# A change to a kernel

A Trainium2 kernel in raw Bass. Each change is traced through the code before it is run; then its result is given, and at the end why.

## The inputs

From the reference program:

~~~python
kernel_name = 'mk_macaron_d1_jaxref_r8_6b4119'
~~~

The reference program's inputs, by name, type and shape:

~~~text
L0_attn_x: float32 [4, 512, 128]
L0_attn_Wq: float32 [64, 64]
L0_attn_Wk: float32 [64, 64]
L0_attn_Wv: float32 [64, 64]
L0_attn_Wo: float32 [128, 64]
L0_attn_bo: float32 [128]
L0_ffn_Wq: float32 [128, 128]
L0_ffn_Wk_c: float32 [128, 32]
L0_ffn_Wv_c: float32 [128, 32]
L0_ffn_Wk: float32 [32, 128]
L0_ffn_Wv: float32 [32, 128]
L0_ffn_Wo: float32 [128, 128]
L0_ffn_W_shared_in: float32 [128, 512]
L0_ffn_W_shared_out: float32 [256, 128]
L0_ffn_W1_shared: float32 [128, 512]
L0_ffn_W2_experts: float32 [8, 256, 128]
L0_ffn_Wg_gate: float32 [128, 2]
L0_ffn_We_gate: float32 [128, 8]
L0_ffn_group_bias: float32 [2]
L0_ffn_expert_bias: float32 [8]
L0_ffn_norm1_w: float32 [128]
L0_ffn_norm2_w: float32 [128]
~~~

## The kernel

This version passes the check below. Parts that the changes do not touch are left out, as marked.

~~~python
from contextlib import ExitStack
import concourse.bass as bass
from concourse import mybir
import numpy as np
F32 = mybir.dt.float32
BF16 = mybir.dt.bfloat16
ALU = mybir.AluOpType
ACT = mybir.ActivationFunctionType
AX = mybir.AxisListType
B, S, C = 4, 512, 128
TT = S // 128
H = 16
HH = H // 2
G4 = H // 4
LAYERS = 3
UNITS = LAYERS * B
E_GRP, EPG = 2, 4
E = E_GRP * EPG
HID = 256
DC = 32
LN_EPS, RMS_EPS = 1e-5, 1e-6
PARTS = 3
COL = 32
VW = 9
ONE_COL = 8
AUG_RING = 3
MAX_RING, EXP_RING = 3, 2
TILES = H * TT
VECTOR_SPLITS = {0}
MAX_LATE = 6
P_RING = 2
def is_ffn(u):
    return u // B != 1
def ffn_index(u):
    return u if u < B else (B if u < 2 * B else u - B)
def before(u):
    return u - 1 if is_ffn(u - 1) else u - 1 - B
def head_dim(u):
    return C // H if is_ffn(u) else C // 2 // H
def product_rows(u):
    return head_dim(u) * PARTS * PARTS
def stack_dmas(u):
    return 2 * PARTS * PARTS + 1 + (product_rows(u) < product_rows(0))
class Banks:
    def __init__(self):
        self.uses = [0, 0]
        self.last = 1
    def one(self):
        self.last ^= 1
        self.uses[self.last] += 1
        return [(self.last, self.uses[self.last] - 1)]
    def two(self):
        return self.one() + self.one()
def prep_steps(u):
    return [(1, ("norm_stats", u)), (3, ("norm_apply", u)), (5, ("x_transpose", u)), (7, ("qk_project", u, 0)),
            (7, ("qk_split", u, 0)), (9, ("v_project", u)), (12, ("qk_project", u, 1)), (12, ("qk_split", u, 1)),
            (16, ("stack", u, 0)), (20, ("stack", u, 1))]
def post_steps(u):
    steps = [(t // 2, ("heads_out", u, t)) for t in range(TT)]
    steps += [(3, ("heads_transpose", u)), (4, ("out_project", u))]
    if not is_ffn(u):
        return steps + [(4, ("unit_out", u))]
    steps += [(5, ("rms_stats", u, 0)), (7, ("rms_apply1", u)), (9, ("x1_transpose", u)), (11, ("logits", u))]
    steps += [(11 + 2 * c, ("mlp_up", u, c)) for c in range(4)]
    steps += [(12 + k, ("router", u, k)) for k in range(8)]
    steps += [(19, ("shared_out", u))]
    steps += [(20 + 2 * t + half, ("expert", u, t, half)) for t in range(TT) for half in range(2)]
    steps += [(29, ("rms_stats", u, 1)), (30, ("rms_apply2", u)), (31, ("unit_out", u))]
    return steps
ONE_BANK = {"x_transpose", "qk_project", "v_project", "heads_transpose", "out_project", "x1_transpose", "logits", "shared_out",
            "expert", "max_rows", "heads_out"}
TWO_BANKS = {"mlp_up"}
def plan():
    order = []
    n_sub = 32
    first_place = -2 * n_sub
    places = [[] for _ in range((UNITS + 4) * n_sub)]
    def put(place, *step):
        places[place - first_place].append(step)
    for i in range(UNITS * n_sub):
        for m in range(2 * (i % n_sub), 2 * (i % n_sub) + 2):
            put(i, "exp_scores", i // n_sub, m // 4, m % 4)
    for u in range(UNITS):
        start = (u - 1) * n_sub + MAX_LATE
        for m in range(TILES):
            put(start + m // 2, "max_scores", u, m // TT, m % TT)
        for half in range(2):
            put(start + n_sub // 2 * (half + 1) - 1, "max_parts", u, half)
            put(start + n_sub // 2 * (half + 1) + (1, 4)[half], "max_rows", u, half)
        for s in range(n_sub // 2):
            late = u * n_sub + min(2 * s + 2, n_sub - 1)
            put(late, "weigh_v", u, s)
            if s % TT == TT - 1:
                put(late, "heads_evacuate", u, s // TT)
    for t in range(-2, UNITS + 1):
        side = []
        if 0 <= t - 1:
            side += post_steps(t - 1)
        if t + 2 < UNITS:
            side += prep_steps(t + 2)
        for place, step in side:
            put(t * n_sub + place, *step)
    order = [step for place in places for step in place]
    banks = Banks()
    out = []
    for step in order:
        name, u = step[0], step[1]
        if name in TWO_BANKS:
            use = banks.two()
        elif name in ONE_BANK:
            use = banks.one()
        else:
            use = []
        out.append((name, u, step[2:], use))
    return out
def macaron(nc, x, w, out):
    steps = plan()
    with ExitStack() as ctx:
        def sb(name, shape, dt=F32):
            return ctx.enter_context(nc.sbuf_tensor(name, shape, dt))
        def sem(name):
            return ctx.enter_context(nc.semaphore(name))
        X = sb("X", [128, B, TT, C])
        src = sb("src", [128, B, TT, C])
        xT = sb("xT", [128, S])
        rope_c = sb("rope_c", [128, S])
# ... lines 127 to 139 left out
        denom = sb("denom", [128, TT, H])
        attn = sb("attn", [128, TT, C])
        attnT = sb("attnT", [128, S])
        squares = sb("squares", [128, TT, C], BF16)
        sums = sb("sums", [128, 2, TT])
        mean_var = sb("mean_var", [128, TT, 2])
        stats = sb("stats", [128, TT, 6])
        var_eps = sb("var_eps", [128, TT])
        rstd = sb("rstd", [128, TT])
        rms = sb("rms", [128, 2, TT])
        rms_in = sb("rms_in", [128, TT])
        x1T = sb("x1T", [128, S])
        tanh = sb("tanh", [128, S])
        hidden = sb("hidden", [128, 4, S])
        prod = sb("prod", [128, 2, EPG, C])
        logit = sb("logit", [128, TT, E_GRP + E])
        g_diff = sb("g_diff", [128, TT, 1])
        second = sb("second", [128, TT, 1])
        first = sb("first", [128, TT, 1])
        g_sign = sb("g_sign", [128, TT, 1])
        e_in = sb("e_in", [128, TT, EPG])
        e_tmp = sb("e_tmp", [128, TT, EPG])
        e_max = sb("e_max", [128, TT, 1])
        z = sb("z", [128, TT, EPG + 1])
        ez = sb("ez", [128, TT, EPG + 1])
        e_sum = sb("e_sum", [128, TT, 1])
        g_den = sb("g_den", [128, TT, 1])
# ... lines 167 to 171 left out
        gate = sb("gate", [128, TT, E])
# ... lines 173 to 195 left out
        ps_max = ctx.enter_context(nc.psum_tensor("ps_max", [128, MAX_RING, S], F32))
        ps_exp = ctx.enter_context(nc.psum_tensor("ps_exp", [128, EXP_RING, S], F32))
        ps_out = ctx.enter_context(nc.psum_tensor("ps_out", [128, S], F32))
        ps = ctx.enter_context(nc.psum_tensor("ps", [128, 2, S], F32))
        scratch = nc.dram_tensor("qk_parts", [2, 2, PARTS, C, S], BF16, kind="Internal").ap()
        scratch_max = nc.dram_tensor("max_parts_rows", [2, PARTS, HH, S], BF16, kind="Internal").ap()
        early_loaded = sem("early_loaded")
        late_loaded = sem("late_loaded")
        x_loaded = sem("x_loaded")
        fused_done = sem("fused_done")
        fused_copied = sem("fused_copied")
        ones_set = sem("ones_set")
        aug_cleared = sem("aug_cleared")
        identb_set = sem("identb_set")
        x0_loaded = sem("x0_loaded")
        pool_seq = sem("pool_seq")
        dve_seq = sem("dve_seq")
        bank_full = [sem("bank_full0"), sem("bank_full1")]
        bank_free = [sem("bank_free0"), sem("bank_free1")]
        stats_done = sem("stats_done")
        rstd_done = sem("rstd_done")
        src_done = sem("src_done")
        part_done = sem("part_done")
        parts_stored = [sem("q_parts_stored"), sem("k_parts_stored")]
        aug_loaded = [sem(f"aug_loaded{i}") for i in range(AUG_RING)]
        max_full = sem("max_full")
        max_done = sem("max_done")
        max_split = sem("max_split")
        maxT_stored = sem("maxT_stored")
        max_loaded = [sem("max_loaded0"), sem("max_loaded1")]
        exp_full = sem("exp_full")
        exp_done = sem("exp_done")
# ... lines 228 to 235 left out
        tanh_done = sem("tanh_done")
        expert_added = sem("expert_added")
# ... lines 238 to 260 left out
        EARLY, LATE = 16 * len(early), 16 * len(late)
        scale = float(np.float32(1) / np.sqrt(np.float32(C // H)))
        uses = {(name, u, *args): use for name, u, args, use in steps}
        def pe_done(engine, *step):
            i, n = uses[step][-1]
            engine.wait_ge(bank_full[i], n + 1)
        def stacked(engine, u):
            engine.wait_ge(aug_loaded[u % AUG_RING], 16 * sum(stack_dmas(v) for v in range(u % AUG_RING, u + 1, AUG_RING)))
        def taken(engine, *step):
            for i, n in uses[step]:
                engine.wait_ge(bank_free[i], n + 1)
        block = ctx.enter_context(nc.Block())
        def split(eng, seq, own_wait, u, qk):
            rows = H * head_dim(u)
            q = qf[0:rows, :]
            taken(eng, "qk_project", u, qk)
            if is_ffn(u):
                seq(eng.tensor_tensor(rope_s[:, :], rope_s[:, :], sinT[:, :], ALU.mult))
                own_wait()
                if u + qk:
                    eng.wait_ge(part_done, PARTS * (2 * u + qk))
                seq(eng.tensor_tensor(q, rope_c[:, :], rope_s[:, :], ALU.add))
                own_wait()
            if u:
                eng.wait_ge(parts_stored[qk], 16 * u)
            h, m, l = (parts[0:rows, qk, c, :] for c in range(PARTS))
            n = PARTS * (2 * u + qk)
            eng.tensor_copy(h, q).then_inc(part_done, 1)
            eng.wait_ge(part_done, n + 1)
            seq(eng.tensor_tensor(rest[0:rows, :], q, h, ALU.subtract))
            own_wait()
            eng.tensor_copy(m, rest[0:rows, :]).then_inc(part_done, 1)
            eng.wait_ge(part_done, n + 2)
            eng.tensor_tensor(l, rest[0:rows, :], m, ALU.subtract).then_inc(part_done, 1)
        @block.sync
        def _(sp):
            sp.dma_start(X[:, 0, :, :], x[0].rearrange("(t p) c -> p t c", p=128)).then_inc(x0_loaded, 16)
            for to, of in early[1::2]:
                sp.dma_start(to, of).then_inc(early_loaded, 16)
            for b in range(1, B):
                sp.dma_start(X[:, b, :, :], x[b].rearrange("(t p) c -> p t c", p=128)).then_inc(x_loaded, 16)
            for to, of in late:
                sp.dma_start(to, of).then_inc(late_loaded, 16)
            for name, u, args, use in steps:
                d, r, f = head_dim(u), u % AUG_RING, ffn_index(u)
                rows = H * d
                if name == "qk_split":
                    qk, = args
                    if u >= 2 and qk == 0:
                        stacked(sp, u - 2)
                    sp.wait_ge(part_done, PARTS * (2 * u + qk + 1))
                    sp.dma_start(scratch[u % 2, qk, :, 0:rows, :].rearrange("c p n -> p c n"),
                                 parts[0:rows, qk, :, :]).then_inc(parts_stored[qk], 16)
                elif name == "stack":
                    qk, = args
                    sp.wait_ge(parts_stored[qk], 16 * (u + 1))
                    if u < 2:
                        sp.wait_ge(aug_cleared, u + 1)
                    if u >= AUG_RING:
                        sp.wait_ge(exp_full, TILES * (u - AUG_RING + 1))
                    aug = (q_aug, k_aug)[qk]
                    v = scratch[u % 2, qk, :, 0:rows, :].rearrange("c (h d) n -> c d h n", d=d)
                    for s in range(PARTS * PARTS):
                        part = s % PARTS if qk else s // PARTS
                        sp.dma_start(aug[d * s:d * s + d, r, :, :], v[part]).then_inc(aug_loaded[r], 16)
                    if qk:
                        p0 = product_rows(u)
                        sp.dma_start(k_aug[p0:p0 + PARTS, r, :, :], ones_row[:, :, :].to_broadcast([PARTS, H, S]))\
                            .then_inc(aug_loaded[r], 16)
                        if p0 < product_rows(0):
                            n = product_rows(0) - p0
                            sp.dma_start(k_aug[p0 + PARTS:p0 + PARTS + n, r, :, :],
                                         k_aug[128 - n:128, r, :, :]).then_inc(aug_loaded[r], 16)
                elif name == "max_rows":
                    half, = args
                    taken(sp, "max_rows", u, half)
                    if u:
                        sp.wait_ge(max_loaded[half], 16 * u)
                    sp.dma_start(scratch_max[half].rearrange("c h n -> (c h) n"), maxT[:, :]).then_inc(maxT_stored, 16)
                    sp.wait_ge(maxT_stored, 16 * (2 * u + half + 1))
                    p0 = product_rows(u)
                    sp.dma_start(q_aug[p0:p0 + PARTS, r, half * HH:(half + 1) * HH, :],
                                 scratch_max[half]).then_inc(max_loaded[half], 16)
                elif name == "unit_out" and u // B == LAYERS - 1:
                    b = u % B
                    sp.wait_ge(x_done, u + 1)
                    sp.dma_start(out[b].rearrange("(t p) c -> p t c", p=128), X[:, b, :, :]).then_inc(stored, 16)
            sp.wait_ge(stored, 16 * B)
        @block.tensor
        def _(pe):
            def bank(use):
                i, n = use
                if n:
                    pe.wait_ge(bank_free[i], n)
                return ps[:, i, :]
            pe.wait_ge(early_loaded, EARLY)
            for i in range(2):
                pe.matmul(ps_out[:, i * C:(i + 1) * C], kcT[:, i, :], kv2[:, i, :], start=True, stop=True).then_inc(fused_done, 1)
            for name, u, args, use in steps:
                d, r, b, f, ffn = head_dim(u), u % AUG_RING, u % B, ffn_index(u), is_ffn(u)
                rows = H * d
                if name == "x_transpose":
                    pe.wait_ge(src_done, u + 1)
                    o = bank(use[0])
                    for t in range(TT):
                        mm = pe.transpose(o[0:rows, t * 128:(t + 1) * 128], src[:, b, t, 0:rows], ident[:, :])
                    mm.then_inc(bank_full[use[0][0]], 1)
                elif name == "qk_project":
                    qk, = args
# ... lines 370 to 372 left out
                    pe.matmul(bank(use[0])[0:rows, :], (wq, wk)[qk][:, :] if ffn else awq[:, qk, :], xT[0:rows, :],
                              start=True, stop=True).then_inc(bank_full[use[0][0]], 1)
                elif name == "v_project":
                    taken(pe, "x_transpose", u)
                    o = bank(use[0])
                    wv_ = wv[:, :] if ffn else awq[:, 2, :]
                    for t in range(TT):
                        mm = pe.matmul(o[:, t * rows:(t + 1) * rows], xT[0:rows, t * 128:(t + 1) * 128], wv_,
                                       start=True, stop=True)
                    mm.then_inc(bank_full[use[0][0]], 1)
                elif name == "max_scores":
                    h, qt = args
# ... lines 385 to 387 left out
                    if n >= MAX_RING:
                        pe.wait_ge(max_done, n - MAX_RING + 1)
                    pe.matmul(ps_max[:, n % MAX_RING, :], q_aug[0:k, r, h, qt * 128:(qt + 1) * 128],
                              k_aug[0:k, r, h, :], start=True, stop=True).then_inc(max_full, 1)
                elif name == "max_rows":
                    half, = args
                    pe.wait_ge(max_split, 2 * u + half + 1)
                    if u + half == 0:
                        pe.wait_ge(identb_set, 1)
                    o = bank(use[0]).bitcast(BF16)
                    for t in range(TT):
                        mm = pe.transpose(o[0:PARTS * HH, t * 128:(t + 1) * 128],
                                          max_parts[:, t, :, :].rearrange("p c h -> p (c h)"), identb[:, :])
                    mm.then_inc(bank_full[use[0][0]], 1)
                elif name == "exp_scores":
                    s, c = args
# ... lines 404 to 407 left out
                    if n >= EXP_RING:
                        pe.wait_ge(exp_done, n - EXP_RING + 1)
                    pe.matmul(ps_exp[:, n % EXP_RING, :], k_aug[:, r, h, kt * 128:(kt + 1) * 128],
                              q_aug[:, r, h, :], start=True, stop=True).then_inc(exp_full, 1)
                elif name == "weigh_v":
                    s, = args
                    g, kt, n = s // TT, s % TT, u * 16 + s
                    pe.wait_ge(exp_done, 4 * (n + 1))
                    if s == 0:
                        taken(pe, "v_project", u)
# ... lines 418 to 424 left out
                elif name == "heads_out":
# ... lines 426 to 431 left out
                    for g in range(G4):
                        mm = pe.transpose(o[:, g * 128:(g + 1) * 128], heads[:, g, t * 128:(t + 1) * 128], ident[:, :])
                    mm.then_inc(bank_full[use[0][0]], 1)
                elif name == "heads_transpose":
                    taken(pe, "heads_out", u, TT - 1)
                    o = bank(use[0])
                    for t in range(TT):
                        mm = pe.transpose(o[0:rows, t * 128:(t + 1) * 128], attn[:, t, 0:rows], ident[:, :])
                    mm.then_inc(bank_full[use[0][0]], 1)
                elif name == "out_project":
                    taken(pe, "heads_transpose", u)
                    o = bank(use[0])
                    for t in range(TT):
                        mm = pe.matmul(o[:, t * C:(t + 1) * C], attnT[0:rows, t * 128:(t + 1) * 128],
                                       wo[:, :] if ffn else awo[:, :], start=True, stop=True)
                    mm.then_inc(bank_full[use[0][0]], 1)
                elif name == "x1_transpose":
                    pe.wait_ge(x1_done, f + 1)
                    o = bank(use[0])
                    for t in range(TT):
                        mm = pe.transpose(o[:, t * 128:(t + 1) * 128], src[:, b, t, :], ident[:, :])
                    mm.then_inc(bank_full[use[0][0]], 1)
                elif name == "logits":
                    taken(pe, "x1_transpose", u)
                    o, n = bank(use[0]), E_GRP + E
                    for t in range(TT):
                        mm = pe.matmul(o[:, t * n:(t + 1) * n], x1T[:, t * 128:(t + 1) * 128], w_gate[:, :],
                                       start=True, stop=True)
                    mm.then_inc(bank_full[use[0][0]], 1)
                elif name == "mlp_up":
                    c, = args
                    taken(pe, "x1_transpose", u)
                    for i in range(2):
                        c0 = i * HID + (c % 2) * 128
                        pe.matmul(bank(use[i]), w_in[:, c // 2, c0:c0 + 128], x1T[:, :], start=True, stop=True)\
                          .then_inc(bank_full[use[i][0]], 1)
                elif name == "shared_out":
                    taken(pe, "mlp_up", u, 1)
                    o = bank(use[0])
                    for t in range(TT):
                        for k in range(2):
                            mm = pe.matmul(o[:, t * C:(t + 1) * C], hidden[:, k, t * 128:(t + 1) * 128],
                                           w_out[:, k, :], start=(k == 0), stop=(k == 1))
                    mm.then_inc(bank_full[use[0][0]], 1)
                elif name == "expert":
                    t, half = args
                    taken(pe, "mlp_up", u, 3)
                    o = bank(use[0])
                    for k in range(2):
                        mm = pe.matmul(o, hidden[:, 2 + k, t * 128:(t + 1) * 128],
                                       w2[:, k, half * EPG:(half + 1) * EPG, :].rearrange("p e n -> p (e n)"),
                                       start=(k == 0), stop=(k == 1))
                    mm.then_inc(bank_full[use[0][0]], 1)
        @block.vector
        def _(dve):
            own = [0]
            def seq(ins):
                own[0] += 1
                ins.then_inc(dve_seq, 1)
            def own_wait():
                dve.wait_ge(dve_seq, own[0])
            def full(use):
                i, n = use
                dve.wait_ge(bank_full[i], n + 1)
                return ps[:, i, :]
            dve.wait_ge(x0_loaded, 16)
            for name, u, args, use in steps:
                d, r, b, f, ffn = head_dim(u), u % AUG_RING, u % B, ffn_index(u), is_ffn(u)
                rows = H * d
                if name == "norm_stats":
                    if u >= B:
                        dve.wait_ge(x_done, u - B + 1)
                    if u == 1:
                        dve.wait_ge(x_loaded, 16 * (B - 1))
                    if u:
                        dve.wait_ge(src_done, u)
                    for t in range(TT):
# ... lines 509 to 529 left out
                elif name == "qk_project" and ffn:
# ... lines 531 to 536 left out
                    dve.tensor_tensor(rope_c[:, :], o, cosT[:, :], ALU.mult)
                    dve.stream_shuffle(rope_s[:, :], o, [i ^ 1 for i in range(32)]).then_inc(bank_free[use[0][0]], 1)
                elif name == "qk_split" and u in VECTOR_SPLITS:
                    split(dve, seq, own_wait, u, *args)
                elif name == "max_scores":
# ... lines 542 to 546 left out
                    dve.tensor_reduce(maxes[:, u % 2, h // HH, qt, h % HH:h % HH + 1], ps_max[:, n % MAX_RING, :],
                                      AX.X, ALU.max).then_inc(max_done, 1)
                elif name == "heads_out":
                    t, = args
# ... lines 551 to 558 left out
                    ins = dve.tensor_tensor(attn[:, t, 0:rows].rearrange("p (h e) -> p h e", e=d), tile[:, :, 0:d],
                                            denom[:, t, :].unsqueeze(2).to_broadcast([128, H, d]), ALU.mult)
                    ins.then_inc(bank_free[use[0][0]], 1)
                elif name == "out_project":
                    o = full(use[0]).rearrange("p (t c) -> p t c", c=C)
                    if ffn:
                        ins = dve.tensor_tensor(src[:, b, :, :], o, src[:, b, :, :], ALU.add)
                        ins.then_inc(bank_free[use[0][0]], 1)
                    else:
                        ins = dve.tensor_tensor(X[:, b, :, :], o, X[:, b, :, :], ALU.add)
                        ins.then_inc(bank_free[use[0][0]], 1)
                elif name == "rms_apply1":
                    dve.wait_ge(rms_done, 2 * f + 1)
# ... lines 572 to 576 left out
                elif name == "logits":
# ... lines 578 to 580 left out
                    ins = dve.tensor_tensor(logit[:, :, :], full(use[0])[:, 0:TT * n].rearrange("p (t n) -> p t n", n=n),
                                            b_gate[:, :, :].to_broadcast([128, TT, n]), ALU.add)
                    ins.then_inc(bank_free[use[0][0]], 1)
                elif name == "router":
                    k, = args
                    if k == 1:
                        dve.wait_ge(router_pool, 4 * f + 1)
                        dve.tensor_reduce(e_max[:, :, :], e_in[:, :, :], AX.X, ALU.max).then_inc(router_dve, 1)
                    elif k == 4:
                        dve.wait_ge(router_act, f + 1)
                        dve.tensor_reduce(e_sum[:, :, :], ez[:, :, 0:EPG], AX.X, ALU.add).then_inc(router_dve, 1)
                    elif k == 6:
                        dve.wait_ge(router_pool, 4 * f + 3)
                        dve.reciprocal(e_rden[:, :, :], e_den[:, :, :]).then_inc(router_dve, 1)
                elif name == "mlp_up":
                    c, = args
                    if f:
                        pe_done(dve, *(("shared_out", before(u)) if c < 2 else ("expert", before(u), TT - 1, 1)))
                    dve.wait_ge(tanh_done, 4 * f + c + 1)
                    ins = dve.scalar_tensor_tensor(out=tanh[:, :], in0=tanh[:, :], scalar=1.0, in1=full(use[0]),
                                                   op0=ALU.add, op1=ALU.mult)
                    ins.then_inc(bank_free[use[0][0]], 1)
                    dve.wait_ge(bank_free[use[0][0]], use[0][1] + 1)
                    ins = dve.scalar_tensor_tensor(out=hidden[:, c, :], in0=tanh[:, :], scalar=0.5, in1=full(use[1]),
                                                   op0=ALU.mult, op1=ALU.mult)
                    ins.then_inc(bank_free[use[1][0]], 1)
                elif name == "shared_out":
                    dve.wait_ge(x1_done, f + 1)
                    ins = dve.tensor_tensor(src[:, b, :, :], full(use[0]).rearrange("p (t c) -> p t c", c=C),
                                            src[:, b, :, :], ALU.add)
                    ins.then_inc(bank_free[use[0][0]], 1)
                elif name == "expert":
                    t, half = args
                    n = (f * TT + t) * 2 + half
                    dve.wait_ge(router_pool, 4 * (f + 1))
                    if n >= 2:
                        dve.wait_ge(expert_added, n // 2)
                    ins = dve.tensor_tensor(prod[:, half, :, :], full(use[0]).rearrange("p (e c) -> p e c", c=C),
                                            gate[:, t, half * EPG:(half + 1) * EPG].unsqueeze(2)
                                            .to_broadcast([128, EPG, C]), ALU.mult)
                    ins.then_inc(bank_free[use[0][0]], 1)
                elif name == "rms_apply2":
                    dve.wait_ge(rms_done, 2 * f + 2)
                    dve.wait_ge(expert_added, TT * (f + 1))
                    for t in range(TT):
                        ins = dve.scalar_tensor_tensor(out=src[:, b, t, :], in0=src[:, b, t, :],
                                                       scalar=rms[:, 1, t:t + 1], in1=n2[:, :],
                                                       op0=ALU.mult, op1=ALU.mult)
                    ins.then_inc(norm_done, 1)
        @block.scalar
        def _(act):
            def full(use):
                i, n = use
                act.wait_ge(bank_full[i], n + 1)
                return ps[:, i, :]
            for to, of in early[0::2]:
                act.dma_start(to, of).then_inc(early_loaded, 16)
            act.wait_ge(early_loaded, EARLY)
            act.activation(identb[:, :], ident[:, :], ACT.Copy).then_inc(identb_set, 1)
            act.wait_ge(ones_set, 1)
            for name, u, args, use in steps:
                d, r, b, f, ffn = head_dim(u), u % AUG_RING, u % B, ffn_index(u), is_ffn(u)
                rows = H * d
                if name == "x_transpose":
                    if u:
                        pe_done(act, "v_project", u - 1)
                    ins = act.activation(xT[0:rows, :], full(use[0])[0:rows, :], ACT.Copy)
                    ins.then_inc(bank_free[use[0][0]], 1)
                elif name == "qk_project" and not ffn:
                    qk, = args
                    act.wait_ge(part_done, PARTS * (2 * u + qk))
                    ins = act.activation(qf[0:rows, :], full(use[0])[0:rows, :], ACT.Copy)
                    ins.then_inc(bank_free[use[0][0]], 1)
                elif name == "v_project":
                    if u >= AUG_RING:
                        act.wait_ge(out_done, 16 * (u - AUG_RING + 1))
                    to = v_aug[:, r, :, :].rearrange("p t (h e) -> p (t h) e", e=VW)[:, :, 0:d]
                    ins = act.activation(to, full(use[0])[:, 0:TT * rows].rearrange("p (m e) -> p m e", e=d), ACT.Copy)
                    ins.then_inc(bank_free[use[0][0]], 1)
                elif name == "max_rows":
                    half, = args
                    if u + half:
                        act.wait_ge(maxT_stored, 16 * (2 * u + half))
                    n = PARTS * HH
                    ins = act.activation(maxT[:, :], full(use[0]).bitcast(BF16)[0:n, 0:S], ACT.Copy)
                    ins.then_inc(bank_free[use[0][0]], 1)
                elif name == "exp_scores":
                    s, c = args
                    n, step = u * TILES + 4 * s + c, u * 16 + s
                    act.wait_ge(exp_full, n + 1)
                    if c == 0 and step >= P_RING:
                        act.wait_ge(out_done, step - P_RING + 1)
                    act.activation(probs[:, step % P_RING, c, :], ps_exp[:, n % EXP_RING, :], ACT.Exp,
                                   scale=scale).then_inc(exp_done, 1)
                elif name == "heads_evacuate":
                    g, = args
                    act.wait_ge(out_done, u * 16 + TT * (g + 1))
                    if u:
                        pe_done(act, "heads_out", u - 1, TT - 1)
                    act.activation(heads[:, g, :], ps_out[:, :], ACT.Copy).then_inc(heads_done, 1)
                elif name == "heads_transpose":
                    if u:
                        pe_done(act, "out_project", u - 1)
                    ins = act.activation(attnT[0:rows, :], full(use[0])[0:rows, :], ACT.Copy)
                    ins.then_inc(bank_free[use[0][0]], 1)
                elif name == "rms_stats":
                    which, = args
                    if which == 0:
                        taken(act, "out_project", u)
                    else:
                        act.wait_ge(expert_added, TT * (f + 1))
                    if f + which:
                        act.wait_ge(sums_done, 2 * f + which)
                    if f:
                        act.wait_ge(rms_done, 2 * f - 1 + which)
                    for t in range(TT):
                        ins = act.activation(squares[:, t, :], src[:, b, t, :], ACT.Square, accum_out=sums[:, which, t:t + 1])
                    ins.then_inc(sums_done, 1)
                elif name == "x1_transpose":
                    if f:
                        pe_done(act, "mlp_up", before(u), 3)
                    ins = act.activation(x1T[:, :], full(use[0]), ACT.Copy)
                    ins.then_inc(bank_free[use[0][0]], 1)
                elif name == "router" and args[0] == 3:
                    act.wait_ge(router_pool, 4 * f + 2)
                    act.activation(ez[:, :, :], z[:, :, :], ACT.Exp).then_inc(router_act, 1)
                elif name == "mlp_up":
                    c, = args
                    if f + c:
                        taken(act, "mlp_up", u if c else before(u), (c - 1) % 4)
                    act.activation(tanh[:, :], full(use[0]), ACT.Tanh, scale=0.5).then_inc(tanh_done, 1)
        @block.gpsimd
        def _(pool):
            own = [0]
            def seq(ins):
                own[0] += 1
                ins.then_inc(pool_seq, 1)
                return ins
            def own_wait():
                pool.wait_ge(pool_seq, own[0])
            seq(pool.memset(v_aug[:, :, :, :], 0.0))
            own_wait()
            seq(pool.memset(power[:, :], -0.5))
# ... lines 724 to 730 left out
            for name, u, args, use in steps:
                d, r, b, f, ffn = head_dim(u), u % AUG_RING, u % B, ffn_index(u), is_ffn(u)
                rows = H * d
                if name == "norm_stats":
# ... lines 735 to 740 left out
                    if u == 0:
                        pool.wait_ge(rstd_done, 1)
                        for places in (slice(0, 1), slice(1, AUG_RING)):
                            seq(pool.memset(k_aug[64:128, places, :, :].bitcast(F32), 0.0))
                            own_wait()
                            pool.memset(q_aug[64:128, places, :, :].bitcast(F32), 0.0).then_inc(aug_cleared, 1)
                            pool.wait_ge(aug_cleared, places.start + 1)
                elif name == "qk_split" and u not in VECTOR_SPLITS:
                    split(pool, seq, own_wait, u, *args)
                elif name == "max_parts":
                    half, = args
                    pool.wait_ge(max_done, u * TILES + TILES // 2 * (half + 1))
                    if u + half:
                        pe_done(pool, "max_rows", *((u, 0) if half else (u - 1, 1)))
# ... lines 755 to 763 left out
                    own_wait()
                    pool.tensor_scalar(l, max_rest[:, :, :], -1.0, None, ALU.mult).then_inc(max_split, 1)
                elif name == "rms_stats":
                    which, = args
# ... lines 768 to 773 left out
                elif name == "router":
                    k, = args
                    wide = [128, TT, EPG]
                    if k == 0:
# ... lines 778 to 790 left out
                        own_wait()
                        pool.tensor_tensor(e_in[:, :, :], e_in[:, :, :], e_tmp[:, :, :], ALU.add).then_inc(router_pool, 1)
                    elif k == 2:
                        pool.wait_ge(router_dve, 3 * f + 1)
# ... lines 795 to 818 left out
                        seq(pool.tensor_tensor(e_w[:, :, :], ez[:, :, 0:EPG], beaten[:, :, :], ALU.mult))
                    elif k == 7:
                        pool.wait_ge(router_dve, 3 * f + 3)
                        own_wait()
                        seq(pool.tensor_tensor(e_w[:, :, :], e_w[:, :, :], e_rden[:, :, :].to_broadcast(wide), ALU.mult))
                        own_wait()
                        if f:
                            taken(pool, "expert", before(u), TT - 1, 1)
                        seq(pool.tensor_tensor(gate[:, :, 0:EPG], e_w[:, :, :], first[:, :, :].to_broadcast(wide), ALU.mult))
                        own_wait()
                        pool.tensor_tensor(gate[:, :, EPG:], e_w[:, :, :], second[:, :, :].to_broadcast(wide), ALU.mult)\
                            .then_inc(router_pool, 1)
                elif name == "expert" and args[1] == 1:
                    t = args[0]
                    taken(pool, "expert", u, t, 0)
                    taken(pool, "expert", u, t, 1)
                    if t == 0:
                        taken(pool, "shared_out", u)
                    seq(pool.tensor_tensor(prod[:, 0, :, :], prod[:, 0, :, :], prod[:, 1, :, :], ALU.add))
                    own_wait()
                    seq(pool.tensor_tensor(prod[:, 0, 0:2, :], prod[:, 0, 0:2, :], prod[:, 0, 2:4, :], ALU.add))
                    own_wait()
                    seq(pool.tensor_tensor(src[:, b, t, :], src[:, b, t, :], prod[:, 0, 0, :], ALU.add))
                    own_wait()
                    pool.tensor_tensor(src[:, b, t, :], src[:, b, t, :], prod[:, 0, 1, :], ALU.add).then_inc(expert_added, 1)
                elif name == "unit_out":
                    if ffn:
                        pool.wait_ge(norm_done, f + 1)
                        if u >= B:
                            pool.wait_ge(x_done, u - B + 1)
                        pool.tensor_tensor(X[:, b, :, :], X[:, b, :, :], src[:, b, :, :], ALU.add).then_inc(x_done, 1)
                    else:
                        taken(pool, "out_project", u)
                        if u == B:
                            pool.wait_ge(late_loaded, LATE)
                        pool.tensor_tensor(X[:, b, :, :], X[:, b, :, :], bo[:, :, :].to_broadcast([128, TT, C]), ALU.add)\
                            .then_inc(x_done, 1)
_PLAIN = ["ffn_Wq", "ffn_Wo", "ffn_Wk", "ffn_Wv", "ffn_W_shared_in", "ffn_W1_shared", "ffn_W_shared_out",
          "ffn_W2_experts", "ffn_Wg_gate", "ffn_We_gate", "ffn_group_bias", "ffn_expert_bias", "ffn_norm1_w",
          "ffn_norm2_w", "attn_bo"]
_TURNED = ["ffn_Wk_c", "ffn_Wv_c", "attn_Wq", "attn_Wk", "attn_Wv", "attn_Wo"]
def shape_constants():
    dh = C // H
    inv = (1.0 / np.power(np.float32(10000.0), np.arange(0, dh, 2, dtype=np.float32) / np.float32(dh))).astype(np.float32)
    ang = np.arange(S, dtype=np.float32)[:, None] * inv[None, :]
    rows = (np.arange(C) % dh) // 2
    sign = np.where(np.arange(C) % 2 == 0, np.float32(-1), np.float32(1))[:, None]
    out = {"cosT": np.cos(ang).T[rows], "sinT": sign * np.sin(ang).T[rows], "ident": np.eye(128)}
    out = {k: np.ascontiguousarray(v, dtype=np.float32) for k, v in out.items()}
    return out
def kernel(**inputs):
# ... lines 870 to 879 left out
    for name, a in arrays.items():
        feed[f"in_{name}_dram"] = a
        aps[name] = nc.dram_tensor(f"in_{name}_dram", a.shape, mybir.dt.from_np(a.dtype), kind="ExternalInput").ap()
    out = nc.dram_tensor("out_0_dram", (B, S, C), F32, kind="ExternalOutput").ap()
# ... lines 884 to 887 left out
~~~

## The check

Each version is built for the chip and then run in the instruction-level simulator with its race detector on. The run must end, and the outputs must be finite and agree with the reference within bounds. A version can fail by a data race, a semaphore race, a deadlock, NaN or inf, wrong values, a read of memory that it has not written, or a refusal by the build. The simulator fills memory that was never written with NaN and refuses most reads of bytes that still belong to an earlier tile.

## Change 1, to the kernel above

~~~diff
--- before.py
+++ after.py
@@ -27,6 +27,7 @@
 MAX_RING, EXP_RING = 3, 2
 TILES = H * TT
 VECTOR_SPLITS = {0}
+VECTOR_EXPERTS = {UNITS - 1}
 MAX_LATE = 6
 P_RING = 2
 def is_ffn(u):
@@ -43,14 +44,17 @@
     return 2 * PARTS * PARTS + 1 + (product_rows(u) < product_rows(0))
 class Banks:
     def __init__(self):
-        self.uses = [0, 0]
-        self.last = 1
-    def one(self):
-        self.last ^= 1
-        self.uses[self.last] += 1
-        return [(self.last, self.uses[self.last] - 1)]
-    def two(self):
-        return self.one() + self.one()
+        self.uses = [0] * (2 + MAX_RING + EXP_RING)
+        self.order = list(range(len(self.uses)))
+    def take(self, count, free):
+        taken = []
+        for _ in range(count):
+            bank = next(i for i in self.order if i < free)
+            self.order.remove(bank)
+            self.order.append(bank)
+            self.uses[bank] += 1
+            taken.append((bank, self.uses[bank] - 1))
+        return taken
 def prep_steps(u):
     return [(1, ("norm_stats", u)), (3, ("norm_apply", u)), (5, ("x_transpose", u)), (7, ("qk_project", u, 0)),
             (7, ("qk_split", u, 0)), (9, ("v_project", u)), (12, ("qk_project", u, 1)), (12, ("qk_split", u, 1)),
@@ -100,18 +104,16 @@
             side += prep_steps(t + 2)
         for place, step in side:
             put(t * n_sub + place, *step)
-    order = [step for place in places for step in place]
     banks = Banks()
     out = []
-    for step in order:
-        name, u = step[0], step[1]
-        if name in TWO_BANKS:
-            use = banks.two()
-        elif name in ONE_BANK:
-            use = banks.one()
-        else:
-            use = []
-        out.append((name, u, step[2:], use))
+    max_end = (UNITS - 2) * n_sub + MAX_LATE + n_sub
+    exp_end = UNITS * n_sub
+    for place, steps in enumerate(places, first_place):
+        free = 2 + MAX_RING * (place >= max_end) + EXP_RING * (place >= exp_end)
+        for step in steps:
+            name, u = step[0], step[1]
+            use = banks.take(2 if name in TWO_BANKS else 1 if name in ONE_BANK else 0, free)
+            out.append((name, u, step[2:], use))
     return out
 def macaron(nc, x, w, out):
     steps = plan()
@@ -149,9 +151,8 @@
         rms = sb("rms", [128, 2, TT])
         rms_in = sb("rms_in", [128, TT])
         x1T = sb("x1T", [128, S])
-        tanh = sb("tanh", [128, S])
         hidden = sb("hidden", [128, 4, S])
-        prod = sb("prod", [128, 2, EPG, C])
+        prod = sb("prod", [128, 2, 2, EPG, C])
         logit = sb("logit", [128, TT, E_GRP + E])
         g_diff = sb("g_diff", [128, TT, 1])
         second = sb("second", [128, TT, 1])
@@ -210,8 +211,10 @@
         x0_loaded = sem("x0_loaded")
         pool_seq = sem("pool_seq")
         dve_seq = sem("dve_seq")
-        bank_full = [sem("bank_full0"), sem("bank_full1")]
-        bank_free = [sem("bank_free0"), sem("bank_free1")]
+        spare = [ps[:, i, :] for i in range(2)] + [ps_max[:, i, :] for i in range(MAX_RING)]
+        spare += [ps_exp[:, i, :] for i in range(EXP_RING)]
+        bank_full = [sem(f"bank_full{i}") for i in range(len(spare))]
+        bank_free = [sem(f"bank_free{i}") for i in range(len(spare))]
         stats_done = sem("stats_done")
         rstd_done = sem("rstd_done")
         src_done = sem("src_done")
@@ -270,6 +273,12 @@
             for i, n in uses[step]:
                 engine.wait_ge(bank_free[i], n + 1)
         block = ctx.enter_context(nc.Block())
+        def experts_added(engine, u):
+            if u in VECTOR_EXPERTS:
+                for t in range(TT):
+                    taken(engine, "expert", u, t, 1)
+            else:
+                engine.wait_ge(expert_added, TT * (ffn_index(u) + 1))
         def split(eng, seq, own_wait, u, qk):
             rows = H * head_dim(u)
             q = qf[0:rows, :]
@@ -352,7 +361,11 @@
                 i, n = use
                 if n:
                     pe.wait_ge(bank_free[i], n)
-                return ps[:, i, :]
+                elif 2 <= i < 2 + MAX_RING:
+                    pe.wait_ge(max_done, UNITS * TILES)
+                elif i >= 2:
+                    pe.wait_ge(exp_done, UNITS * TILES)
+                return spare[i]
             pe.wait_ge(early_loaded, EARLY)
             for i in range(2):
                 pe.matmul(ps_out[:, i * C:(i + 1) * C], kcT[:, i, :], kv2[:, i, :], start=True, stop=True).then_inc(fused_done, 1)
@@ -493,7 +506,7 @@
             def full(use):
                 i, n = use
                 dve.wait_ge(bank_full[i], n + 1)
-                return ps[:, i, :]
+                return spare[i]
             dve.wait_ge(x0_loaded, 16)
             for name, u, args, use in steps:
                 d, r, b, f, ffn = head_dim(u), u % AUG_RING, u % B, ffn_index(u), is_ffn(u)
@@ -594,14 +607,12 @@
                         dve.reciprocal(e_rden[:, :, :], e_den[:, :, :]).then_inc(router_dve, 1)
                 elif name == "mlp_up":
                     c, = args
-                    if f:
-                        pe_done(dve, *(("shared_out", before(u)) if c < 2 else ("expert", before(u), TT - 1, 1)))
                     dve.wait_ge(tanh_done, 4 * f + c + 1)
-                    ins = dve.scalar_tensor_tensor(out=tanh[:, :], in0=tanh[:, :], scalar=1.0, in1=full(use[0]),
+                    ins = dve.scalar_tensor_tensor(out=hidden[:, c, :], in0=hidden[:, c, :], scalar=1.0, in1=full(use[0]),
                                                    op0=ALU.add, op1=ALU.mult)
                     ins.then_inc(bank_free[use[0][0]], 1)
                     dve.wait_ge(bank_free[use[0][0]], use[0][1] + 1)
-                    ins = dve.scalar_tensor_tensor(out=hidden[:, c, :], in0=tanh[:, :], scalar=0.5, in1=full(use[1]),
+                    ins = dve.scalar_tensor_tensor(out=hidden[:, c, :], in0=hidden[:, c, :], scalar=0.5, in1=full(use[1]),
                                                    op0=ALU.mult, op1=ALU.mult)
                     ins.then_inc(bank_free[use[1][0]], 1)
                 elif name == "shared_out":
@@ -611,17 +622,30 @@
                     ins.then_inc(bank_free[use[0][0]], 1)
                 elif name == "expert":
                     t, half = args
-                    n = (f * TT + t) * 2 + half
                     dve.wait_ge(router_pool, 4 * (f + 1))
-                    if n >= 2:
-                        dve.wait_ge(expert_added, n // 2)
-                    ins = dve.tensor_tensor(prod[:, half, :, :], full(use[0]).rearrange("p (e c) -> p e c", c=C),
-                                            gate[:, t, half * EPG:(half + 1) * EPG].unsqueeze(2)
-                                            .to_broadcast([128, EPG, C]), ALU.mult)
-                    ins.then_inc(bank_free[use[0][0]], 1)
+                    o = full(use[0]).rearrange("p (e c) -> p e c", c=C)
+                    if u in VECTOR_EXPERTS:
+                        if t == half == 0:
+                            taken(dve, "shared_out", u)
+                        for e in range(EPG):
+                            ins = dve.scalar_tensor_tensor(out=src[:, b, t, :], in0=o[:, e, :],
+                                                           scalar=gate[:, t, half * EPG + e:half * EPG + e + 1],
+                                                           in1=src[:, b, t, :], op0=ALU.mult, op1=ALU.add)
+                            if e < EPG - 1:
+                                seq(ins)
+                                own_wait()
+                        ins.then_inc(bank_free[use[0][0]], 1)
+                        dve.wait_ge(bank_free[use[0][0]], use[0][1] + 1)
+                    else:
+                        n = sum(TT for v in range(u) if is_ffn(v)) + t
+                        if n >= 2 and half == 0:
+                            dve.wait_ge(expert_added, n - 1)
+                        dve.tensor_tensor(prod[:, n % 2, half, :, :], o,
+                                          gate[:, t, half * EPG:(half + 1) * EPG].unsqueeze(2)
+                                          .to_broadcast([128, EPG, C]), ALU.mult).then_inc(bank_free[use[0][0]], 1)
                 elif name == "rms_apply2":
                     dve.wait_ge(rms_done, 2 * f + 2)
-                    dve.wait_ge(expert_added, TT * (f + 1))
+                    experts_added(dve, u)
                     for t in range(TT):
                         ins = dve.scalar_tensor_tensor(out=src[:, b, t, :], in0=src[:, b, t, :],
                                                        scalar=rms[:, 1, t:t + 1], in1=n2[:, :],
@@ -632,7 +656,7 @@
             def full(use):
                 i, n = use
                 act.wait_ge(bank_full[i], n + 1)
-                return ps[:, i, :]
+                return spare[i]
             for to, of in early[0::2]:
                 act.dma_start(to, of).then_inc(early_loaded, 16)
             act.wait_ge(early_loaded, EARLY)
@@ -688,7 +712,7 @@
                     if which == 0:
                         taken(act, "out_project", u)
                     else:
-                        act.wait_ge(expert_added, TT * (f + 1))
+                        experts_added(act, u)
                     if f + which:
                         act.wait_ge(sums_done, 2 * f + which)
                     if f:
@@ -706,9 +730,9 @@
                     act.activation(ez[:, :, :], z[:, :, :], ACT.Exp).then_inc(router_act, 1)
                 elif name == "mlp_up":
                     c, = args
-                    if f + c:
-                        taken(act, "mlp_up", u if c else before(u), (c - 1) % 4)
-                    act.activation(tanh[:, :], full(use[0]), ACT.Tanh, scale=0.5).then_inc(tanh_done, 1)
+                    if f:
+                        pe_done(act, *(("shared_out", before(u)) if c < 2 else ("expert", before(u), TT - 1, 1)))
+                    act.activation(hidden[:, c, :], full(use[0]), ACT.Tanh, scale=0.5).then_inc(tanh_done, 1)
         @block.gpsimd
         def _(pool):
             own = [0]
@@ -828,19 +852,20 @@
                         own_wait()
                         pool.tensor_tensor(gate[:, :, EPG:], e_w[:, :, :], second[:, :, :].to_broadcast(wide), ALU.mult)\
                             .then_inc(router_pool, 1)
-                elif name == "expert" and args[1] == 1:
+                elif name == "expert" and args[1] == 1 and u not in VECTOR_EXPERTS:
                     t = args[0]
                     taken(pool, "expert", u, t, 0)
                     taken(pool, "expert", u, t, 1)
                     if t == 0:
                         taken(pool, "shared_out", u)
-                    seq(pool.tensor_tensor(prod[:, 0, :, :], prod[:, 0, :, :], prod[:, 1, :, :], ALU.add))
-                    own_wait()
-                    seq(pool.tensor_tensor(prod[:, 0, 0:2, :], prod[:, 0, 0:2, :], prod[:, 0, 2:4, :], ALU.add))
-                    own_wait()
-                    seq(pool.tensor_tensor(src[:, b, t, :], src[:, b, t, :], prod[:, 0, 0, :], ALU.add))
-                    own_wait()
-                    pool.tensor_tensor(src[:, b, t, :], src[:, b, t, :], prod[:, 0, 1, :], ALU.add).then_inc(expert_added, 1)
+                    p = prod[:, (f * TT + t) % 2, :, :, :]
+                    seq(pool.tensor_tensor(p[:, 0, :, :], p[:, 0, :, :], p[:, 1, :, :], ALU.add))
+                    own_wait()
+                    seq(pool.tensor_tensor(p[:, 0, 0:2, :], p[:, 0, 0:2, :], p[:, 0, 2:4, :], ALU.add))
+                    own_wait()
+                    seq(pool.tensor_tensor(src[:, b, t, :], src[:, b, t, :], p[:, 0, 0, :], ALU.add))
+                    own_wait()
+                    pool.tensor_tensor(src[:, b, t, :], src[:, b, t, :], p[:, 0, 1, :], ALU.add).then_inc(expert_added, 1)
                 elif name == "unit_out":
                     if ffn:
                         pool.wait_ge(norm_done, f + 1)
~~~

### Trace

**Step 1. Inventory of the diff.**
- `VECTOR_EXPERTS = {UNITS - 1}`, which is {11}.
- `Banks` becomes a least-recently-used list over 7 banks; `take(count, free)` uses those below `free`.
- `plan()` sets `free` to 2, then 5, then 7, by place.
- `tanh` goes (2 KiB per partition); `prod` grows from 4 to 8 KiB with a leading ring of 2.
- `spare` maps banks 0–1 to `ps`, 2–4 to `ps_max`, 5–6 to `ps_exp`; there are 7 `bank_full` and 7 `bank_free` semaphores.
- `experts_added` is new; PE `bank()` gains first-use waits; the `full()` helpers return `spare[i]`.
- `mlp_up`: ACT writes tanh into `hidden[:, c, :]`, DVE works there in place, and the waits move.
- `expert`: unit 11 accumulates on DVE into `src`; other units use `prod[:, n % 2, half]`. Pool skips unit 11.

**Step 2. Does the new allocator keep the early bank sequence?** With `free` = 2 the order list starts [0..6]. The first take gives 0, the second gives 1, then the list is [2,3,4,5,6,0,1] and the takes alternate 0, 1. The old code, with `last` = 1 and an XOR, also began at 0. `enumerate(places, first_place)` starts at -64, matching `places[place - first_place]`. The step order is unchanged, and the last place used is 384+31 = 415, inside the list's end of 447.

**Step 3. Are the `ps_max` banks released only when the scores are finished?** `max_end` = 10·32+6+32 = 358. Unit 11's `max_scores` starts at (11-1)·32+6 = 326 and runs to 326+31 = 357. From place 358 on the first takes go to 2, 3, 4, whose n is 0. PE then meets `pe.wait_ge(max_done, UNITS * TILES)`, 12·64 = 768. Only the DVE reductions raise that semaphore, once per score tile, so 768 means that every read is over. Later uses wait `bank_free[i]` ≥ n, chained behind that. The DVE reductions precede all steps at 358 or later, so the wait can be met. Unit 11's second `max_rows` is at 326+32+4 = 362; it lands in the freed area and takes the same guard. No conflict remains on banks 2–4.

**Step 4. The same for `ps_exp`.** `exp_end` = 384; the last `exp_scores` is at place 383. Bank 5 or 6 with n = 0 falls through to `exp_done` ≥ 768, raised by ACT once per tile. ACT waits there on `out_done`, from `weigh_v` at places up to 11·32+31 = 383, ahead on PE. The first use is at 384 or later, so no cycle closes.

**Step 5. Did two-bank alternation carry an order that is now lost?** In the tail PE can run up to seven banks ahead.
- `heads_transpose` waits for `heads_out` t = 3; the earlier t writes come from the same DVE queue, strict FIFO, whose completions precede it.
- `attn` rewritten for unit 11: DVE waits for a `bank_full` of PE's `heads_out(11)`, and PE has run `heads_transpose(10)` before; matmuls complete in program order, as the Trainium skill's TensorE page states.
- `attnT` has `pe_done(act, "out_project", u - 1)`; `x1T` has `pe_done(act, "mlp_up", before(u), 3)`.
- `shared_out` waits for `mlp_up` c = 1; `hidden[:, 0]` was finished earlier on DVE, and the c = 1 second operation follows a wait on the c = 1 first.
Every such read has an explicit wait or its producer's queue behind it. Parts of `heads_out` and `logits` are left out.

**Step 6. `hidden` as the tanh buffer.** Old waits removed: ACT's `taken(act, "mlp_up", ...)`, protecting single `tanh`, and DVE's `pe_done`, protecting `hidden` from overwrite while PE reads. Now ACT has the latter. For u = 8, `before(8)` is 7-4 = 3, since unit 7 is not ffn; c = 0 and 1 wait for `shared_out(3)`, c = 2 and 3 for `expert(3, 3, 1)`. PE's readers of those columns finish there. DVE then writes only after `tanh_done` ≥ 4f+c+1, inheriting the order. Trips for f = 0: counts 1, 2, 3, 4; for f = 7: 29 to 32. Can ACT overwrite tanh before DVE uses it? Columns c differ, so the removed `taken` wait has nothing left to protect. In place, the first operation raises `bank_free[use0]` and DVE waits for it before the second; each takes one PSUM input. The waited PE steps lie in earlier units and do not depend on later ACT work, so no deadlock appears.

**Step 7. The `prod` ring.** n counts ffn units before u: for u = 8 it is 4·4 = 16 + t, equal to `f * TT + t` with f = 4, so Pool's index `(f * TT + t) % 2` agrees. At n = 2, half 0, DVE waits `expert_added` ≥ 1: tile 0, the slot's last user, is added. At n = 16 it waits 15, meaning 0..14 done, and 14 used slot 0. At n = 27 it waits 26. Half 1 follows on the same queue. Pool waits for both halves through `taken` before reading. Pool's internal steps have `own_wait()` between dependent operations. The slots close.

**Step 8. Unit 11 on DVE.** ffn index is 7. Before (0,0): `taken(dve, "shared_out", u)` orders the first `src` update. For e = 0, 1, 2 `seq(ins)` and `own_wait()` follow; e = 3 raises `bank_free` and DVE waits for n+1. Thus each read of `src[:, b, t, :]` follows a finished write, also from half 0 to half 1. Operands: `o[:, e, :]` in PSUM [128,128], `src` fp32 in SBUF, scalar `gate[...]` [128,1] fp32. This has one PSUM tensor input, and is legal. Columns `half * EPG + e` run 0–7; `gate` is complete at `router_pool` ≥ 32. The sum is the same with a different fp32 order.

**Step 9. Could anyone still wait for unit 11's `expert_added`?** Pool raises it 28 times in all. The printed waiters, DVE `rms_apply2` and ACT `rms_stats` with which = 1, now call `experts_added`, which for 11 waits the free of each (t,1). The eighth expert step reuses a bank, but `bank_free` values only rise and each use is chained to the last. Pool's `unit_out` waits `norm_done`. Pool's `rms_stats` lines are left out; Pool itself produces the semaphore.

**Step 10. Semaphores and space.** For one bank, use n+1 is written only after `bank_free` reaches n+1, so no two increments compete for a wait. Ten semaphores are added. SBUF changes by +4-2 = +2 KiB per partition; the total cannot be formed from the printed lines. PSUM allocation is unchanged, eight banks.

**Step 11. Weighing.** No fault was found. The riskiest new access is PE writing the borrowed `ps_max` and `ps_exp` banks, closed by the waits for 768 on `max_done` and `exp_done`; next is ACT writing `hidden`, closed by its moved `pe_done`. What remains is unseen lines and SBUF room. The forecast is that the version passes.

Verdict before the run: it passes the check (chance of passing: 85 in 100).

### Result

The version passed the check.

## Why change 1 passed

A near version failed with a data race:

~~~text
RaceCondition: Single-core race (core 0)
READ(src) without proper synchronization with prior op WRITE(src) which is DVE instruction #1288, but this READ is only synchronized with DVE instructions through #1287.
Prior Instruction I-8742 : DVE TensorTensor wait:S[bank_full2]>=7 out=[dt.float32@src_set+1536:[[2048, 128], [1, 512]]] in=[dt.float32@ps_max_set:[[1536, 128], [1, 512]], dt.float32@src_set+1536:[[2048, 128], [1, 512]]] op=AluOpType.add  update:S[bank_free2]++1
[cut]
~~~

From that version to this one:

~~~diff
--- before.py
+++ after.py
@@ -626,5 +626,6 @@
                     o = full(use[0]).rearrange("p (e c) -> p e c", c=C)
                     if u in VECTOR_EXPERTS:
-                        own_wait()
+                        if t == half == 0:
+                            taken(dve, "shared_out", u)
                         for e in range(EPG):
                             ins = dve.scalar_tensor_tensor(out=src[:, b, t, :], in0=o[:, e, :],
~~~

The place most easily broken is unit 11's expert sum, which the change moves onto DVE. There each operation reads `src[:, b, t, :]` as `in1`, and the first of them comes right after DVE's own `shared_out` step has written all of `src[:, b, :, :]`. Being on one queue does not make that read safe: the Trainium skill's VectorE page says that the pipeline drain is not a data-visibility fence and that a same-engine read-after-write wants a semaphore.

The passing line is `if t == half == 0:` with `taken(dve, "shared_out", u)`. It waits for the `bank_free` increment that the `shared_out` addition itself makes. After that, `own_wait()` orders e = 0 to 2, and the wait on `bank_free[use[0][0]]` orders e = 3 before the next step.

The near version had `own_wait()` there instead. That waits for `dve_seq`, which the `shared_out` instruction does not raise: it ends in `ins.then_inc(bank_free[use[0][0]], 1)`. The message's writer is this one: a TensorTensor add into `src_set+1536`, which is b = 3, from bank 2 in `ps_max`, whose seventh use (`bank_full2` at 7) is unit 11's `shared_out`; the `out_project` addition has the same form but takes one of the two `ps` banks there. The message says that the READ is synchronized only through #1287, one short of #1288. The reader is not printed; likely it is the first `scalar_tensor_tensor` of unit 11's expert step.

The trace in hindsight. Step 8 decided it: it names `taken(dve, "shared_out", u)` as ordering the first `src` update, then follows the e and half chain. Recounted: `max_end` 358, last `max_scores` place 357, `exp_end` 384, 12·64 = 768, n = 16 + t for u = 8, 28 `expert_added` increments and 10 new semaphores all hold. Steps 5 and 9 rested partly on left-out lines (`heads_out`, `logits`, Pool's `rms_stats`), as they say; step 10 left the SBUF total open. The pass settles these for the simulator and the build, not for the chip.

To carry over. When an accumulation moves onto the engine that wrote its starting value, check that a wait or an explicit drain that covers the writer comes before the first read, for example a wait on the very semaphore the writer raises; a wait on the engine's own sequence counter does not cover an instruction issued after the last one that incremented that counter.
